# A change to a kernel

A Trainium2 kernel in raw Bass. Each change is traced through the code before it is run; then its result is given, and at the end why.

## The inputs

The reference program's inputs, by name, type and shape:

~~~text
x: float32 [8, 512, 1024]
ctx_512: float32 [8, 512, 256]
L0_ffn_select_weight: float32 [8, 1024, 8]
L0_ffn_select_mean_diff: float32 [8, 1024]
L0_ffn_imp_center: float32 [8]
L0_ffn_imp_slope: float32 [8]
L0_ffn_lora_update: float32 [8, 1024, 8]
L0_ffn_lora_degen: float32 [8, 1024, 8]
L0_ffn_bias_w: float32 [8, 1024]
L0_ffn_debias_w: float32 [8, 1024]
~~~

## The kernel

This version passes the check below. Parts that the changes do not touch are left out, as marked.

~~~python
import concourse.bass as bass
from concourse import mybir
from contextlib import ExitStack
def xattn_ffn(nc: bass.Bass, x, ctx_in, sel_w, sel_mu, imp_center, imp_slope, lora_up, lora_dn,
              bias_w, debias_w, out):
    f32, f16 = mybir.dt.float32, mybir.dt.float16
    ALU = mybir.AluOpType
    ACT = mybir.ActivationFunctionType
    AX = mybir.AxisListType
    P = 128
    B, S, E = x.shape
    CE = ctx_in.shape[2]
    D = 32
    KV = CE // D
    G = E // D // KV
    ST = S // P
    CB = CE // P
    NX, _, NS = sel_w.shape
    EC = E // P
    UNITS = B * KV
    TILES = B * ST
    EPS = 1e-5
    UP = 16.0
    EXP_SCALE = 1.0 / (UP * UP * D ** 0.5)
    SHIFT_UNIT = 4096.0
    NP3 = 3 * D
    STACK = NP3 + 1
    NE = NX * NS
    WC = 2 * NE + NX
    ONE_ROW = 96
    assert NE + NX <= ONE_ROW and G * D == P and S == 512 and NE + NX <= P
    q_scr = nc.dram_tensor("q_split", [B, 2, KV, P, S], f16, kind="Internal").ap()
    k_scr = nc.dram_tensor("k_split", [B, 2, CB, P, S], f16, kind="Internal").ap()
    o_scr = nc.dram_tensor("attended", [B, S, G, KV, D], f32, kind="Internal").ap()
    def wait(eng, sem, count):
        if not isinstance(count, int) or count > 0:
            eng.wait_ge(sem, count)
    with ExitStack() as keep:
        sem = lambda name: keep.enter_context(nc.semaphore(name))
        ident = keep.enter_context(nc.sbuf_tensor("ident", [P, P], f32))
        ones = keep.enter_context(nc.sbuf_tensor("ones", [P, P], f32))
        power = keep.enter_context(nc.sbuf_tensor("power", [P, 1], f32))
        consts_set, ident_set = sem("consts_set"), sem("ident_set")
        SLOTS = 4
        q_stack = keep.enter_context(nc.sbuf_tensor("q_stack", [STACK, SLOTS, G, S], f16))
        k_stack = keep.enter_context(nc.sbuf_tensor("k_stack", [STACK, SLOTS, S], f16))
        q_high = keep.enter_context(nc.sbuf_tensor("q_high", [P, SLOTS, S], f16))
        k_high = keep.enter_context(nc.sbuf_tensor("k_high", [P, SLOTS, S], f16))
        s_in = [sem(f"s_in{i}") for i in range(SLOTS)]
        m_in = [sem(f"m_in{i}") for i in range(SLOTS)]
        rows_set = sem("rows_set")
        def load_unit(sp, u):
            b, h, slot = u // KV, u % KV, u % SLOTS
            c, rows = h * D // P, slice(h * D % P, h * D % P + D)
            sp.dma_start(q_high[:, slot], q_scr[b, 0, h]).then_inc(m_in[slot], 16)
            for g in range(G):
                sp.dma_start(k_high[g * D:(g + 1) * D, slot], k_scr[b, 0, c, rows]).then_inc(m_in[slot], 16)
            for row, part in enumerate((0, 0, 1)):
                sp.dma_start(q_stack[row * D:(row + 1) * D, slot],
                             q_scr[b, part, h].rearrange("(g d) s -> d g s", d=D)).then_inc(s_in[slot], 16)
            for row, part in enumerate((0, 1, 0)):
                sp.dma_start(k_stack[row * D:(row + 1) * D, slot], k_scr[b, part, c, rows]).then_inc(s_in[slot], 16)
        xa0 = keep.enter_context(nc.sbuf_tensor("xa0", [P, ST, E], f32))
        at0 = keep.enter_context(nc.sbuf_tensor("at0", [P, ST, E], f32))
        GROUPS = 3
# ... lines 66 to 68 left out
        kb = lambda name, shape: keep.enter_context(nc.sbuf_tensor(name, shape, f32))
# ... lines 70 to 85 left out
        with ExitStack() as own:
            sb = lambda name, shape, dt: own.enter_context(nc.sbuf_tensor(name, shape, dt))
# ... lines 88 to 96 left out
            q_ps = own.enter_context(nc.psum_tensor("q_ps", [P, 2, KV, P], f32))
            k_ps = own.enter_context(nc.psum_tensor("k_ps", [P, 2, 4, P], f32))
# ... lines 99 to 102 left out
            turned, high_done, low_done = sem("turned"), sem("high_done"), sem("low_done")
            block = own.enter_context(nc.Block())
            def batches(eng, body):
                body(0, False)
                with eng.Fori(1, B - 1) as b:
                    body(b, False)
                body(B - 1, True)
            @block.sync
            def _(sp):
                def load(b, t):
                    n = ST * b + t
                    wait(sp, xn_done, n - ST + 1)
                    wait(sp, turned, n - ST + 1)
                    sp.dma_start(xin[:, t, :], x[bass.ds(b, 1), t * P:(t + 1) * P, :]
                                 .rearrange("o p e -> (o p) e")).then_inc(x_in[t], 16)
                    sp.dma_start(cin[:, t, :], ctx_in[bass.ds(b, 1), t * P:(t + 1) * P, :]
                                 .rearrange("o p e -> (o p) e")).then_inc(x_in[t], 16)
                def store(b, pair):
                    n = ST * b + 2 * pair
                    wait(sp, low_done, 2 * n + 4)
                    cols = slice(2 * pair * P, (2 * pair + 2) * P)
                    sp.dma_start(q_scr[bass.ds(b, 1), :, :, :, cols].rearrange("o l h p s -> p (o l h) s"),
                                 q_parts[:, pair].rearrange("p l h s -> p (l h) s")
                                 ).then_inc(split_out[pair], 16)
                    sp.dma_start(k_scr[bass.ds(b, 1), :, :, :, cols].rearrange("o l h p s -> p (o l h) s"),
                                 k_parts[:, pair].rearrange("p l h s -> p (l h) s")
                                 ).then_inc(split_out[pair], 16)
                def body(b, last):
                    for t in range(ST):
                        if not last:
                            load(b + 1, t)
                        elif t == 0:
                            for pair in range(2):
                                sp.wait_ge(split_out[pair], 32)
                            for u in range(SLOTS):
                                load_unit(sp, u)
                        if t % 2 == 1:
                            store(b, t // 2)
                for t in range(ST):
                    load(0, t)
                for dst, src in ((sel_sb, sel_w), (upd_sb, lora_up), (deg_sb, lora_dn)):
                    sp.dma_start(dst[:].rearrange("p n c s -> p n (c s)"),
                                 src.rearrange("n (p c) s -> p n (c s)", c=EC)).then_inc(w_in, 16)
                sp.dma_start(mu_sb[:], sel_mu.rearrange("n (p c) -> p n c", c=EC)).then_inc(w_in, 16)
                sp.dma_start(deb_sb[:], debias_w.rearrange("n (p c) -> p n c", c=EC)).then_inc(w_in, 16)
                sp.wait_ge(zeroed, 3)
                sp.dma_start(down[NE:NE + NX, :], bias_w).then_inc(w_in, 16)
                sp.dma_start(c_part[0:1, WC:WC + NX], imp_center.rearrange("(o n) -> o n", o=1)).then_inc(w_in, 16)
                sp.dma_start(c_part[0:1, WC + NX:], imp_slope.rearrange("(o n) -> o n", o=1)).then_inc(w_in, 16)
                batches(sp, body)
                for pair in range(2):
                    sp.wait_ge(split_out[pair], 32 * B)
                sp.wait_ge(w_in, 128)
            @block.gpsimd
            def _(pool):
                pool.memset(ident[:], 0.0).then_inc(ident_set, 1)
                pool.memset(ones[:], 1.0).then_inc(consts_set, 1)
                pool.memset(power[:], -0.5).then_inc(consts_set, 1)
                pool.wait_ge(ident_set, 1)
                pool.affine_select(out=ident[:], in_=ident[:], compare_op=ALU.not_equal, fill=1.0,
                                   base=0, pattern=[[-1, P]], channel_multiplier=1
                                   ).then_inc(consts_set, 1)
                pool.memset(c_part[:], 0.0).then_inc(zeroed, 1)
                pool.memset(down[:], 0.0).then_inc(zeroed, 1)
                pool.memset(mix[:], 0.0).then_inc(zeroed, 1)
                for n in range(NX):
                    pool.memset(rank[:, n:n + 1], float(NX - n)).then_inc(zeroed, 1)
                pool.wait_ge(zeroed, 3 + NX)
                pool.memset(down[ONE_ROW:ONE_ROW + 1, :], 1.0).then_inc(zeroed, 1)
                pool.wait_ge(zeroed, 4 + NX)
                pool.memset(k_stack[NP3:STACK], SHIFT_UNIT).then_inc(rows_set, 1)
                pool.wait_ge(rows_set, 1)
                pool.wait_ge(consts_set, 3)
                def body(b, last):
                    for t in range(ST):
                        n, k = ST * b + t, t % 2
                        wait(pool, var_ready, n + 1)
                        wait(pool, xn_done, n - 1)
                        pool.tensor_tensor(rstd[:, k:k + 1], var_eps[:, k:k + 1], power[:], ALU.pow
                                           ).then_inc(rstd_done, 1)
                batches(pool, body)
            @block.vector
            def _(dve):
                def low(out, ps, high, n, which):
                    wait(dve, high_done, 2 * n + 1 + which)
                    dve.scalar_tensor_tensor(out=out, in0=ps, scalar=UP, in1=high, op0=ALU.mult,
                                             op1=ALU.subtract).then_inc(low_done, 1)
                def low_q(n, t):
                    k, pair, cols = t % 2, t // 2 % 2, slice(t % 2 * P, (t % 2 + 1) * P)
                    low(q_parts[:, pair, 1, :, cols], q_ps[:, k], q_parts[:, pair, 0, :, cols], n, 0)
                def low_k(n, t):
                    k, pair, cols = t % 2, t // 2 % 2, slice(t % 2 * P, (t % 2 + 1) * P)
                    low(k_parts[:, pair, 1, :, cols], k_ps[:, k, 0:CB], k_parts[:, pair, 0, :, cols], n, 1)
                def variance(n, t, between):
                    k = t % 2
                    dve.wait_ge(x_in[t % ST], 32 * ((n - t % ST) // ST + 1))
                    dve.bn_stats(stats[:, k, 0, :], xin[:, t % ST, 0:512])
                    dve.bn_stats(stats[:, k, 1, :], xin[:, t % ST, 512:1024]).then_inc(stats_done, 1)
                    dve.wait_ge(stats_done, n + 1)
                    between()
                    dve.bn_aggr(mv[:, k, :], stats[:, k]).then_inc(mv_done, 1)
                def centre(n, t):
                    k = t % 2
                    dve.wait_ge(rstd_done, n + 1)
                    wait(dve, turned, n - 1)
                    dve.tensor_scalar(xn[:, k, :], xin[:, t % ST, :], mv[:, k, 0:1], rstd[:, k:k + 1],
                                      ALU.subtract, ALU.mult).then_inc(xn_done, 1)
                def eps(n, t):
                    k = t % 2
                    dve.wait_ge(mv_done, n + 1)
                    wait(dve, rstd_done, n - 1)
                    dve.tensor_scalar_add(var_eps[:, k:k + 1], mv[:, k, 1:2], EPS).then_inc(var_ready, 1)
                nothing = lambda: None
                def body(b, last):
                    for t in range(ST):
                        n = ST * b + t
                        before = not isinstance(n, int) or n > 0
                        more = not (last and t == ST - 1)
                        if more:
                            variance(n + 1, t + 1, lambda: centre(n, t))
                        else:
                            centre(n, t)
                        if before:
                            low_q(n - 1, t + 3)
                        if more:
                            eps(n + 1, t + 1)
                        if before:
                            low_k(n - 1, t + 3)
                variance(0, 0, nothing)
                eps(0, 0)
                batches(dve, body)
                low_q(TILES - 1, ST - 1)
                low_k(TILES - 1, ST - 1)
            @block.tensor
            def _(pe):
                pe.wait_ge(consts_set, 3)
                def body(b, last):
                    for t in range(ST):
                        n, k = ST * b + t, t % 2
                        pe.wait_ge(xn_done, n + 1)
                        wait(pe, low_done, 2 * n - 2)
                        for h in range(KV):
                            pe.transpose(q_ps[:, k, h, :], xn[:, k, h * P:(h + 1) * P], ident[:])
                        for c in range(CB):
                            ins = pe.transpose(k_ps[:, k, c, :], cin[:, t, c * P:(c + 1) * P], ident[:])
                        ins.then_inc(turned, 1)
                batches(pe, body)
            @block.scalar
            def _(act):
                def body(b, last):
                    for t in range(ST):
                        n, k, pair, half = ST * b + t, t % 2, t // 2, t % 2
                        cols = slice(half * P, (half + 1) * P)
                        act.wait_ge(turned, n + 1)
                        if half == 0:
                            wait(act, split_out[pair], 32 * b)
                        act.activation(q_parts[:, pair, 0, :, cols], q_ps[:, k], ACT.Copy, scale=UP
                                       ).then_inc(high_done, 1)
                        act.activation(k_parts[:, pair, 0, :, cols], k_ps[:, k, 0:CB], ACT.Copy, scale=UP
                                       ).then_inc(high_done, 1)
                batches(act, body)
        with ExitStack() as own:
            sb = lambda name, shape, dt: own.enter_context(nc.sbuf_tensor(name, shape, dt))
            row_max = sb("row_max", [P, 2, G * ST], f32)
            shift = sb("shift", [G * ST, 2, P], f16)
            v_in = sb("v_in", [P, 2, ST, D], f32)
            probs = sb("probs", [P, 2, ST, G, S], f32)
            sums = sb("sums", [P, 2, 2, G, S], f32)
            den_t = sb("den_t", [P, S], f32)
            inv = sb("inv", [P, 2, S // D], f32)
            o_t = sb("o_t", [P, 2, S], f32)
            HALF = KV // 2
            o_all = sb("o_all", [P, 2, S // D, HALF, D], f32)
            s_ps = own.enter_context(nc.psum_tensor("s_ps", [P, G, S], f32))
            st_ps = own.enter_context(nc.psum_tensor("st_ps", [P, 2, S], f32))
            o_ps = own.enter_context(nc.psum_tensor("o_ps", [P, S], f32))
            den_ps = own.enter_context(nc.psum_tensor("den_ps", [P, S], f32))
            shift_in = [sem("shift_in0"), sem("shift_in1")]
            v_sem = [sem("v_in0"), sem("v_in1")]
            a_out = [sem("a_out0"), sem("a_out1")]
            max_scored, reduced, max_turned = sem("max_scored"), sem("reduced"), sem("max_turned")
            shift_made, scored, exped, pv_done = sem("shift_made"), sem("scored"), sem("exped"), sem("pv_done")
            front_done, back_done, den_done = sem("front_done"), sem("back_done"), sem("den_done")
            o_taken, den_taken, inv_made, o_made = sem("o_taken"), sem("den_taken"), sem("inv_made"), sem("o_made")
            block = own.enter_context(nc.Block())
            NSC = ST * G
            AHEAD = 2
            live = lambda u: 0 <= u < UNITS
            @block.gpsimd
            def _(pool):
                def normalise(u):
                    half, h = u // HALF % 2, u % HALF
                    wait(pool, inv_made, u + 1)
                    wait(pool, o_taken, u + 1)
                    wait(pool, a_out[half], 64 * (u // KV))
                    pool.tensor_tensor(o_all[:, half, :, h, :],
                                       o_t[:, u % 2].rearrange("p (a d) -> p a d", d=D),
                                       inv[:, u % 2].unsqueeze(2).to_broadcast([P, S // D, D]),
                                       ALU.mult).then_inc(o_made, 1)
                for u in range(UNITS + 2):
                    if live(u - 1):
                        wait(pool, exped, NSC * u)
                        wait(pool, den_done, u - 2)
                        pool.tensor_tensor(sums[:, (u - 1) % 2, 1], probs[:, (u - 1) % 2, 2],
                                           probs[:, (u - 1) % 2, 3], ALU.add).then_inc(back_done, 1)
                    if live(u - 2):
                        normalise(u - 2)
                    if live(u):
                        wait(pool, exped, NSC * u + NSC // 2)
                        wait(pool, den_done, u - 1)
                        pool.tensor_tensor(sums[:, u % 2, 0], probs[:, u % 2, 0], probs[:, u % 2, 1],
                                           ALU.add).then_inc(front_done, 1)
            @block.sync
            def _(sp):
                def send_shift(u):
                    wait(sp, shift_made, u + 1)
                    sp.dma_start(q_stack[NP3:STACK, u % SLOTS].rearrange("r g s -> r (g s)"),
                                 shift[:, u % 2, :]).then_inc(shift_in[u % 2], 16)
                def load_v(u):
                    wait(sp, pv_done, ST * (u - 1))
                    sp.dma_start(v_in[:, u % 2], ctx_in[u // KV, :, u % KV * D:(u % KV + 1) * D]
                                 .rearrange("(t p) d -> p t d", p=P)).then_inc(v_sem[u % 2], 16)
                def store_half(u):
                    b, half = u // KV, u // HALF % 2
                    wait(sp, o_made, u + 1)
                    for g in range(G):
                        sp.dma_start(o_scr[b, :, g, half * HALF:(half + 1) * HALF, :]
                                     .rearrange("(a c) h d -> c a (h d)", c=D),
                                     o_all[g * D:(g + 1) * D, half].rearrange("c a h d -> c a (h d)")
                                     ).then_inc(a_out[half], 16)
                for u in range(-AHEAD, UNITS + 3):
                    if live(u + 1):
                        load_v(u + 1)
                        send_shift(u + 1)
                    if live(u - 3) and (u - 3) % HALF == HALF - 1:
                        store_half(u - 3)
                    if SLOTS <= u + 3 < UNITS:
                        wait(sp, scored, NSC * u)
                        load_unit(sp, u + 3)
                    if u == UNITS - 1:
                        for half in range(2):
                            sp.wait_ge(a_out[half], 64)
                        for t in range(ST):
                            sp.dma_start(xa0[:, t, :], x_tiles[t]).then_inc(t_in[t], 16)
                            sp.dma_start(at0[:, t, :], a_tiles[t]).then_inc(t_in[t], 16)
                for half in range(2):
                    sp.wait_ge(a_out[half], 64 * B)
            @block.tensor
            def _(pe):
                pe.wait_ge(rows_set, 1)
                def score_rows(u, t):
                    if t == 0:
                        wait(pe, m_in[u % SLOTS], 16 * (G + 1) * (u // SLOTS + 1))
                    wait(pe, reduced, ST * u + t)
                    for g in range(G):
                        rows = slice(g * D, (g + 1) * D)
                        last = pe.matmul(s_ps[:, g, :], q_high[rows, u % SLOTS, t * P:(t + 1) * P],
                                         k_high[rows, u % SLOTS, :], start=True, stop=True)
                    last.then_inc(max_scored, 1)
                def score_keys(u, t, pair):
                    if t == 0 and pair == 0:
                        wait(pe, s_in[u % SLOTS], 96 * (u // SLOTS + 1))
                        wait(pe, shift_in[u % 2], 16 * (u // 2 + 1))
                    for g in (2 * pair, 2 * pair + 1):
                        n = t * G + g
                        wait(pe, exped, NSC * u + n - 1)
                        pe.matmul(st_ps[:, n % 2, :], k_stack[:, u % SLOTS, t * P:(t + 1) * P],
                                  q_stack[:, u % SLOTS, g, :], start=True, stop=True).then_inc(scored, 1)
                def gather(u, t):
                    if t == 0:
                        wait(pe, v_sem[u % 2], 16 * (u // 2 + 1))
                        wait(pe, o_taken, u)
                    wait(pe, exped, NSC * u + G * (t + 1))
                    for g in range(G):
                        last = pe.matmul(o_ps[g * D:(g + 1) * D, :], v_in[:, u % 2, t, :],
                                         probs[:, u % 2, t, g, :], start=(t == 0), stop=(t == ST - 1))
                    last.then_inc(pv_done, 1)
                def denominators(u):
                    wait(pe, front_done, u + 1)
                    wait(pe, back_done, u + 1)
                    wait(pe, shift_made, min(u + 3, UNITS))
                    wait(pe, den_taken, u)
                    for part in range(2):
                        for g in range(G):
                            last = pe.matmul(den_ps[g * D:(g + 1) * D, :], ones[:, 0:D],
                                             sums[:, u % 2, part, g, :], start=(part == 0), stop=(part == 1))
                    last.then_inc(den_done, 1)
                def turn_max(u):
                    wait(pe, reduced, ST * (u + 1))
                    wait(pe, den_taken, u - 2)
                    wait(pe, shift_made, u)
                    pe.transpose(den_ps[0:G * ST, 0:P], row_max[:, u % 2, :], ident[:]).then_inc(max_turned, 1)
                def ffn_weights():
                    pe.wait_ge(reduced, ST * UNITS)
                    pe.wait_ge(prep, 1)
                    for half in range(2):
                        for i in range(4):
                            last = pe.transpose(s_ps[0:NE, half, i * P:(i + 1) * P],
                                                deg_cols[:, 4 * half + i, :], ident[:])
                        last.then_inc(down_turned, 1)
                    pe.wait_ge(prep, 5)
                    pe.matmul(s_ps[:, 2, 0:WC + 2 * NX], ones[:], c_part[:], start=True, stop=True
                              ).then_inc(folded, 1)
                for u in range(-AHEAD, UNITS + 2):
                    for t in range(ST):
                        if live(u + AHEAD):
                            score_rows(u + AHEAD, t)
                        if live(u):
                            score_keys(u, t, 0)
                        if t == 0:
                            if live(u - 1):
                                gather(u - 1, ST - 1)
                        elif live(u):
                            gather(u, t - 1)
                        if t == ST - 1 and live(u - 1):
                            denominators(u - 1)
                        if live(u):
                            score_keys(u, t, 1)
                        if t == 0 and live(u + 1):
                            turn_max(u + 1)
                    if u == UNITS - 1:
                        ffn_weights()
            @block.scalar
            def _(act):
                def ffn_weights():
                    for half in range(2):
                        act.wait_ge(down_turned, half + 1)
                        act.activation(down[0:NE, :].rearrange("m (p c) -> m c p", c=EC)[:, 4 * half:4 * half + 4, :],
                                       s_ps[0:NE, half].rearrange("m (c p) -> m c p", p=P), ACT.Copy
                                       ).then_inc(down_copied, 1)
                    act.wait_ge(folded, 1)
                    act.activation(cst[:], s_ps[:, 2, 0:WC + 2 * NX], ACT.Copy).then_inc(cst_done, 1)
                    act.wait_ge(cst_done, 1)
                    act.activation(neg_slope[:], cst[:, WC + NX:], ACT.Copy, scale=-1.0).then_inc(cst_done, 1)
                def make_shift(u):
                    wait(act, max_turned, u + 1)
                    wait(act, shift_in[u % 2], 16 * (u // 2))
                    act.activation(shift[:, u % 2, :], den_ps[0:G * ST, 0:P], ACT.Copy,
                                   scale=-1.0 / SHIFT_UNIT).then_inc(shift_made, 1)
                for u in range(-1, UNITS):
                    for t in range(ST):
                        if live(u):
                            s = u % 2
                            wait(act, pv_done, ST * (u - 2) + t + 1)
                            wait(act, front_done if t < ST // 2 else back_done, u - 1)
                            for g in range(G):
                                n = t * G + g
                                wait(act, scored, NSC * u + n + 1)
                                act.activation(probs[:, s, t, g, :], st_ps[:, n % 2, :], ACT.Exp,
                                               scale=EXP_SCALE).then_inc(exped, 1)
                        if t == 0 and live(u + 1):
                            make_shift(u + 1)
                ffn_weights()
            @block.vector
            def _(dve):
                def ffn_weights():
                    dve.wait_ge(w_in, 128)
                    dve.wait_ge(zeroed, 4 + NX)
                    for n, w in enumerate((sel_sb, upd_sb)):
                        dve.tensor_copy(w_all[:, :, n * NE:(n + 1) * NE].rearrange("p c (n s) -> p c n s", n=NX),
                                        w[:].rearrange("p n c s -> p c n s"))
                    dve.tensor_copy(deg_cols[:].rearrange("p c (n s) -> p c n s", n=NX),
                                    deg_sb[:].rearrange("p n c s -> p c n s"))
                    dve.tensor_scalar(w_all[:, :, 2 * NE:], mu_sb[:].rearrange("p n c -> p c n"), -2.0, None,
                                      ALU.mult).then_inc(prep, 1)
                    for n, (w, m) in enumerate(((sel_sb, mu_sb), (upd_sb, deb_sb))):
                        dve.tensor_tensor(prod[:, n], w[:].rearrange("p n c s -> p n s c"),
                                          m[:].unsqueeze(2).to_broadcast([P, NX, NS, EC]), ALU.mult)
                    dve.scalar_tensor_tensor(out=prod[:, 2, :, 0, :], in0=mu_sb[:], scalar=-1.0, in1=mu_sb[:],
                                             op0=ALU.mult, op1=ALU.mult).then_inc(prep, 1)
                    dve.wait_ge(prep, 2)
                    for n in range(2):
                        dve.reduce_sum(c_part[:, n * NE:(n + 1) * NE],
                                       prod[:, n].rearrange("p n s c -> p (n s) c"), AX.X).then_inc(prep, 1)
                    dve.reduce_sum(c_part[:, 2 * NE:WC], prod[:, 2, :, 0, :], AX.X).then_inc(prep, 1)
                def largest(u, t):
                    if t == 0:
                        wait(dve, max_turned, u - 1)
                    wait(dve, max_scored, ST * u + t + 1)
                    dve.reduce_max(row_max[:, u % 2, t:G * ST:ST], s_ps[:], AX.X).then_inc(reduced, 1)
                def take_rows(u):
                    wait(dve, pv_done, ST * (u + 1))
                    wait(dve, o_made, u - 1)
                    dve.transpose(o_t[:, u % 2, :], o_ps[:]).then_inc(o_taken, 1)
                def take_denominators(u):
                    wait(dve, den_done, u + 1)
                    wait(dve, inv_made, u)
                    dve.transpose(den_t[:], den_ps[:]).then_inc(den_taken, 1)
                def invert(u):
                    wait(dve, den_taken, u + 1)
                    wait(dve, o_made, u - 1)
                    dve.reciprocal(inv[:, u % 2, :], den_t[:, 0:S:D]).then_inc(inv_made, 1)
                for u in range(-AHEAD, UNITS + 2):
                    if u == UNITS - AHEAD:
                        ffn_weights()
                    for t in range(ST):
                        if live(u + AHEAD):
                            largest(u + AHEAD, t)
                        if t == 0 and live(u - 1):
                            take_rows(u - 1)
                        if t == 1 and live(u - 2):
                            invert(u - 2)
                        if t == ST - 1 and live(u - 1):
                            take_denominators(u - 1)
        with ExitStack() as own:
            sb = lambda name, shape, dt: own.enter_context(nc.sbuf_tensor(name, shape, dt))
            xa = [xa0] + [sb(f"xa{i}", [P, ST, E], f32) for i in range(1, GROUPS)]
            at = [at0, sb("at1", [P, ST, E], f32)]
            y = sb("y", [P, 2, E], f32)
            yT = sb("yT", [P, 2, EC, P], f32)
            x_out = sb("x_out", [P, ST, E], f32)
            mixT = sb("mixT", [P, ST, P], f32)
            stats = sb("stats3", [P, 2, 2, 6], f32)
            mv = sb("mv3", [P, GROUPS, ST, 2], f32)
            var_eps = sb("var_eps3", [P, 2], f32)
            neg_mean = sb("neg_mean", [P, 2], f32)
            rstd = sb("rstd3", [P, GROUPS, ST], f32)
            neg_mr = sb("neg_mr", [P, GROUPS, ST], f32)
            z_sb = sb("z_sb", [P, ST, WC], f32)
            sq = sb("sq", [P, ST, NE], f32)
            rows = sb("rows", [P, 12, ST, NX], f32)
            y_sq = sb("y_sq", [P, 2, ST], f32)
            top = sb("top", [P, 2, ST], f32)
            z_e = sb("z_e", [P, ST, NX], f32)
            x_scale = sb("x_scale", [P, GROUPS, ST], f32)
            skip_part = sb("skip_part", [P, ST], f32)
            y_ps = own.enter_context(nc.psum_tensor("y_ps", [P, 2, EC, P], f32))
            z_ps = own.enter_context(nc.psum_tensor("z_ps", [P, 2, 256], f32))
            mix_ps = own.enter_context(nc.psum_tensor("mix_ps", [P, ST, P], f32))
            r_ps = own.enter_context(nc.psum_tensor("r_ps", [P, E], f32))
            x_summed = sem("x_summed")
            t_out = [sem(f"t_out{i}") for i in range(ST)]
            ln_chain, gate_chain = sem("ln_chain"), sem("gate_chain")
            var_ready, rstd_done, y_done = sem("var_ready3"), sem("rstd_done3"), sem("y_done")
            y_turned, yT_done, z_done = sem("y_turned"), sem("yT_done"), sem("z_done")
            z_read, e_ready, e_done, mix_done = sem("z_read"), sem("e_ready"), sem("e_done"), sem("mix_done")
            mix_turned, mixT_done, r_done, final = sem("mix_turned"), sem("mixT_done"), sem("r_done"), sem("final")
            block = own.enter_context(nc.Block())
            def steps(eng, body):
                for q in range(B + 1):
                    body(q, q % GROUPS, q < B, q > 0)
            o_tiles = out.rearrange("b (t p) e -> (b t) p e", p=P)
            @block.sync
            def _(sp):
                def load(q, k, t):
                    n = ST * q + t
                    wait(sp, x_summed, n - 2 * ST + 1)
                    sp.dma_start(xa[k][:, t, :], x_tiles[n]).then_inc(t_in[ST * k + t], 16)
                    sp.dma_start(at[q % 2][:, t, :], a_tiles[n]).then_inc(t_in[ST * k + t], 16)
                def store(q, t):
                    n = ST * q + t
                    sp.wait_ge(final, n + 1)
                    sp.dma_start(o_tiles[n],
                                 x_out[:, t, :]).then_inc(t_out[t], 16)
                def body(q, k, more, before):
                    following = more and not (isinstance(q, int) and q == B - 1)
                    if following:
                        for t in range(ST - 1):
                            load(q + 1, (k + 1) % GROUPS, t)
                    if before and not (isinstance(q, int) and q == 1):
                        store(q - 2, ST - 1)
                    if following:
                        load(q + 1, (k + 1) % GROUPS, ST - 1)
                    if before:
                        for t in range(ST - 1):
                            store(q - 1, t)
                steps(sp, body)
                store(B - 1, ST - 1)
                for t in range(ST):
                    sp.wait_ge(t_out[t], 16 * B)
            @block.gpsimd
            def _(pool):
                def add(q, k, t):
                    wait(pool, t_in[ST * k + t], 32 * (q // GROUPS + 1))
                    pool.tensor_tensor(xa[k][:, t, :].rearrange("p (h g d) -> p h g d", h=KV, g=G),
                                       xa[k][:, t, :].rearrange("p (h g d) -> p h g d", h=KV, g=G),
                                       at[q % 2][:, t, :].rearrange("p (g h d) -> p h g d", h=KV, g=G),
                                       ALU.add).then_inc(x_summed, 1)
                for t in range(ST):
                    add(0, 0, t)
                def body(q, k, more, before):
                    for t in range(ST):
                        if more:
                            n = ST * q + t
                            wait(pool, var_ready, n + 1)
                            pool.tensor_tensor(rstd[:, k, t:t + 1], var_eps[:, t % 2:t % 2 + 1], power[:],
                                               ALU.pow).then_inc(rstd_done, 1)
                            wait(pool, rstd_done, 2 * n + 1)
                            pool.tensor_tensor(neg_mr[:, k, t:t + 1], rstd[:, k, t:t + 1],
                                               neg_mean[:, t % 2:t % 2 + 1], ALU.mult).then_inc(rstd_done, 1)
                    if q + 1 < B:
                        for t in range(ST):
                            add(q + 1, (k + 1) % GROUPS, t)
                steps(pool, body)
            @block.tensor
            def _(pe):
                def turn(q, t):
                    n = ST * q + t
                    wait(pe, y_done, n + 1)
                    wait(pe, yT_done, n - 1)
                    for c in range(EC):
                        last = pe.transpose(y_ps[:, t % 2, c, :], y[:, t % 2, c:E:EC], ident[:])
                    last.then_inc(y_turned, 1)
                def project(q, t):
                    n = ST * q + t
                    wait(pe, yT_done, n + 1)
                    if t % 2 == 0:
                        wait(pe, z_read, ST // 2 * q + t // 2)
                    for c in range(EC):
                        last = pe.matmul(z_ps[:, t % 2, 0:WC], yT[:, t % 2, c, :], w_all[:, c, :],
                                         start=(c == 0), stop=(c == EC - 1))
                    last.then_inc(z_done, 1)
                def turn_mix(q):
                    wait(pe, mix_done, q + 1)
                    wait(pe, mixT_done, q)
                    for t in range(ST):
                        last = pe.transpose(mix_ps[:, t, :], mix[:, t, :], ident[:])
                    last.then_inc(mix_turned, 1)
                def result(q, t):
                    n = ST * q + t
                    wait(pe, mixT_done, q + 1)
                    wait(pe, final, n)
                    for half in range(2):
                        last = pe.matmul(r_ps[:, half * 512:(half + 1) * 512], mixT[:, t, :],
                                         down[:, half * 512:(half + 1) * 512], start=True, stop=True)
                    last.then_inc(r_done, 1)
                def body(q, k, more, before):
                    following = more and not (isinstance(q, int) and q == B - 1)
                    if not before:
                        turn(q, 0)
                        turn(q, 1)
                        project(q, 0)
                        turn(q, 2)
                        project(q, 1)
                    if before:
                        turn_mix(q - 1)
                        result(q - 1, 0)
                    if more:
                        turn(q, 3)
                        project(q, 2)
                    if before:
                        result(q - 1, 1)
                    if following:
                        turn(q + 1, 0)
                    if more:
                        project(q, 3)
                    if before:
                        result(q - 1, 2)
                    if following:
                        turn(q + 1, 1)
                        project(q + 1, 0)
                    if before:
                        result(q - 1, 3)
                    if following:
# ... lines 657 to 660 left out
            def _(act):
                def normalise(q, k, t):
                    n = ST * q + t
                    wait(act, rstd_done, 2 * n + 2)
                    wait(act, y_turned, n - 1)
                    act.activation(y[:, t % 2, :], xa[k][:, t, :], ACT.Identity, scale=rstd[:, k, t:t + 1],
                                   bias=neg_mr[:, k, t:t + 1]).then_inc(y_done, 1)
                def copy_yT(q, t):
                    n = ST * q + t
                    wait(act, y_turned, n + 1)
                    wait(act, z_done, n - 1)
                    act.activation(yT[:, t % 2], y_ps[:, t % 2], ACT.Copy).then_inc(yT_done, 1)
                def body(q, k, more, before):
                    following = more and not (isinstance(q, int) and q == B - 1)
                    after = (k + 1) % GROUPS
                    if not before:
                        normalise(q, k, 0)
                        normalise(q, k, 1)
                        copy_yT(q, 0)
                        normalise(q, k, 2)
                        copy_yT(q, 1)
                        normalise(q, k, 3)
                        copy_yT(q, 2)
                    if before:
                        wait(act, mix_turned, q)
                        act.activation(mixT[:], mix_ps[:], ACT.Copy).then_inc(mixT_done, 1)
                    if following:
                        normalise(q + 1, after, 0)
                    if more:
                        copy_yT(q, 3)
                    if following:
                        normalise(q + 1, after, 1)
                        copy_yT(q + 1, 0)
                        normalise(q + 1, after, 2)
                    if more:
                        wait(act, e_ready, q + 1)
                        act.activation(z_e[:], rows[:, 7], ACT.Exp).then_inc(e_done, 1)
                    if following:
                        copy_yT(q + 1, 1)
                        normalise(q + 1, after, 3)
                        copy_yT(q + 1, 2)
                steps(act, body)
            @block.vector
            def _(dve):
                LN = 2
                ARGS, GATE = 7, 15
                def moments(q, k, t):
                    n, s = ST * q + t, t % 2
                    wait(dve, x_summed, n + 1)
                    dve.bn_stats(stats[:, s, 0, :], xa[k][:, t, 0:512])
                    dve.bn_stats(stats[:, s, 1, :], xa[k][:, t, 512:1024]).then_inc(ln_chain, 1)
                    dve.wait_ge(ln_chain, LN * n + 1)
                    dve.bn_aggr(mv[:, k, t, :], stats[:, s]).then_inc(ln_chain, 1)
                    dve.wait_ge(ln_chain, LN * n + 2)
                    wait(dve, rstd_done, 2 * n - 2)
                    dve.tensor_scalar(neg_mean[:, s:s + 1], mv[:, k, t, 0:1], -1.0, None, ALU.mult)
                    dve.tensor_scalar_add(var_eps[:, s:s + 1], mv[:, k, t, 1:2], EPS).then_inc(var_ready, 1)
                def read_z(q, pair):
                    n = ST * q + 2 * pair
                    wait(dve, mix_done, q)
                    wait(dve, z_done, n + 2)
                    dve.tensor_tensor(z_sb[:, 2 * pair:2 * pair + 2, :], z_ps[:, :, 0:WC],
                                      cst[:, 0:WC].unsqueeze(1).to_broadcast([P, 2, WC]), ALU.subtract
                                      ).then_inc(z_read, 1)
                row = lambda j: rows[:, j]
                over = lambda v: v.unsqueeze(1).to_broadcast([P, ST, NX])
                each = lambda v: v.unsqueeze(2).to_broadcast([P, ST, NX])
                def linker(q, done):
                    count = [done]
                    def link(ins):
                        count[0] += 1
                        ins.then_inc(gate_chain, 1)
                        dve.wait_ge(gate_chain, GATE * q + count[0])
                    return link, count
                def scores(q, k):
# ... lines 736 to 749 left out
                    dve.tensor_scalar_min(row(7), row(6), 87.0).then_inc(e_ready, 1)
                    assert count[0] == ARGS, count
                def gates(q, k):
                    link, count = linker(q, ARGS)
# ... lines 754 to 767 left out
                    dve.tensor_tensor(mix[:, :, 0:NE].rearrange("p t (n s) -> p t n s", n=NX),
                                      z_sb[:, :, NE:2 * NE].rearrange("p t (n s) -> p t n s", n=NX),
                                      mix[:, :, NE:NE + NX].unsqueeze(3).to_broadcast([P, ST, NX, NS]),
                                      ALU.mult).then_inc(mix_done, 1)
                    assert count[0] == GATE, count
                def finish(q, k, t):
                    n = ST * q + t
                    wait(dve, r_done, n + 1)
                    wait(dve, t_out[t], 16 * q)
                    dve.scalar_tensor_tensor(out=x_out[:, t, :], in0=xa[k][:, t, :],
                                             scalar=x_scale[:, k, t:t + 1], in1=r_ps[:], op0=ALU.mult,
                                             op1=ALU.add).then_inc(final, 1)
                def body(q, k, more, before):
                    following = more and not (isinstance(q, int) and q == B - 1)
                    after, last = (k + 1) % GROUPS, (k - 1) % GROUPS
                    if not before:
                        for t in range(ST):
                            moments(q, k, t)
# ... lines 786 to 789 left out
                    if following:
                        moments(q + 1, after, 1)
                    if before:
                        finish(q - 1, last, 0)
                    if following:
                        moments(q + 1, after, 2)
                    if before:
                        finish(q - 1, last, 1)
                    if following:
                        moments(q + 1, after, 3)
                    if more:
                        read_z(q, 1)
                        scores(q, k)
                    if before:
                        finish(q - 1, last, 2)
                    if more:
                        gates(q, k)
                    if before:
                        finish(q - 1, last, 3)
                steps(dve, body)
_INS = ['x', 'ctx_512', 'L0_ffn_select_weight', 'L0_ffn_select_mean_diff', 'L0_ffn_imp_center',
        'L0_ffn_imp_slope', 'L0_ffn_lora_update', 'L0_ffn_lora_degen', 'L0_ffn_bias_w',
        'L0_ffn_debias_w']
def kernel(**inputs):
# ... lines 814 to 819 left out
    for name in _INS:
        a = _np.ascontiguousarray(inputs[name])
        arrays[f"in_{name}_dram"] = a
        args.append(nc.dram_tensor(f"in_{name}_dram", a.shape, _mybir.dt.from_np(a.dtype), kind="ExternalInput").ap())
    args.append(nc.dram_tensor("out_0_dram", inputs['x'].shape, _mybir.dt.float32, kind="ExternalOutput").ap())
# ... lines 825 to 828 left out
~~~

## The check

Each version is built for the chip and then run in the instruction-level simulator with its race detector on. The run must end, and the outputs must be finite and agree with the reference within bounds. A version can fail by a data race, a semaphore race, a deadlock, NaN or inf, wrong values, a read of memory that it has not written, or a refusal by the build. The simulator fills memory that was never written with NaN and refuses most reads of bytes that still belong to an earlier tile. The race detector takes semaphore waits and drains, with what follows from them, as order. Queue order serves between TensorE's matmuls and transposes, except in the row-tile case below; on another engine it does not order a compute instruction's write after an earlier compute instruction's read, whatever the distance. It also counts as data races, when nothing orders them, two engines on one PSUM bank and 32-partition quadrant, reads included; two matmuls from different row tiles of one tiling mode into one bank and quadrant; and two Pool instructions in which different Q7 cores both read or both write the same 16 partitions, the cores being counted from each operand's start partition. A wait on an engine's compute instruction covers its earlier compute instructions. Most reads of SBUF or PSUM bytes last written under another tensor's name are refused, padding included.

## Change 1, to the kernel above

~~~diff
--- before.py
+++ after.py
@@ -263,6 +263,7 @@
                 batches(act, body)
         with ExitStack() as own:
             sb = lambda name, shape, dt: own.enter_context(nc.sbuf_tensor(name, shape, dt))
+            BANKS = 3
             row_max = sb("row_max", [P, 2, G * ST], f32)
             shift = sb("shift", [G * ST, 2, P], f16)
             v_in = sb("v_in", [P, 2, ST, D], f32)
@@ -274,9 +275,8 @@
             HALF = KV // 2
             o_all = sb("o_all", [P, 2, S // D, HALF, D], f32)
             s_ps = own.enter_context(nc.psum_tensor("s_ps", [P, G, S], f32))
-            st_ps = own.enter_context(nc.psum_tensor("st_ps", [P, 2, S], f32))
+            st_ps = own.enter_context(nc.psum_tensor("st_ps", [P, BANKS, S], f32))
             o_ps = own.enter_context(nc.psum_tensor("o_ps", [P, S], f32))
-            den_ps = own.enter_context(nc.psum_tensor("den_ps", [P, S], f32))
             shift_in = [sem("shift_in0"), sem("shift_in1")]
             v_sem = [sem("v_in0"), sem("v_in1")]
             a_out = [sem("a_out0"), sem("a_out1")]
@@ -288,6 +288,11 @@
             NSC = ST * G
             AHEAD = 2
             live = lambda u: 0 <= u < UNITS
+            PLACES, MAX_PLACE, DEN_PLACE = NSC + 2, G, NSC - 1
+            place = lambda n: n + (n >= MAX_PLACE) + (n + 1 >= DEN_PLACE)
+            score_at = {place(n): n for n in range(NSC)}
+            assert PLACES % BANKS == 0 and MAX_PLACE not in score_at and DEN_PLACE not in score_at
+            bank_of = lambda at: at % BANKS
             @block.gpsimd
             def _(pool):
                 def normalise(u):
@@ -359,14 +364,22 @@
                         last = pe.matmul(s_ps[:, g, :], q_high[rows, u % SLOTS, t * P:(t + 1) * P],
                                          k_high[rows, u % SLOTS, :], start=True, stop=True)
                     last.then_inc(max_scored, 1)
+                def bank_free(u, at):
+                    step, before = (u, at - BANKS) if at >= BANKS else (u - 1, at - BANKS + PLACES)
+                    if before == MAX_PLACE:
+                        wait(pe, shift_made, min(step + 2, UNITS))
+                    elif before == DEN_PLACE:
+                        wait(pe, den_taken, min(step, UNITS))
+                    else:
+                        wait(pe, exped, min(NSC * step + score_at[before] + 1, NSC * UNITS))
                 def score_keys(u, t, pair):
                     if t == 0 and pair == 0:
                         wait(pe, s_in[u % SLOTS], 96 * (u // SLOTS + 1))
                         wait(pe, shift_in[u % 2], 16 * (u // 2 + 1))
                     for g in (2 * pair, 2 * pair + 1):
                         n = t * G + g
-                        wait(pe, exped, NSC * u + n - 1)
-                        pe.matmul(st_ps[:, n % 2, :], k_stack[:, u % SLOTS, t * P:(t + 1) * P],
+                        bank_free(u, place(n))
+                        pe.matmul(st_ps[:, bank_of(place(n)), :], k_stack[:, u % SLOTS, t * P:(t + 1) * P],
                                   q_stack[:, u % SLOTS, g, :], start=True, stop=True).then_inc(scored, 1)
                 def gather(u, t):
                     if t == 0:
@@ -380,18 +393,17 @@
                 def denominators(u):
                     wait(pe, front_done, u + 1)
                     wait(pe, back_done, u + 1)
-                    wait(pe, shift_made, min(u + 3, UNITS))
+                    bank_free(u + 1, DEN_PLACE)
                     wait(pe, den_taken, u)
                     for part in range(2):
                         for g in range(G):
-                            last = pe.matmul(den_ps[g * D:(g + 1) * D, :], ones[:, 0:D],
+                            last = pe.matmul(st_ps[g * D:(g + 1) * D, bank_of(DEN_PLACE), :], ones[:, 0:D],
                                              sums[:, u % 2, part, g, :], start=(part == 0), stop=(part == 1))
                     last.then_inc(den_done, 1)
                 def turn_max(u):
                     wait(pe, reduced, ST * (u + 1))
-                    wait(pe, den_taken, u - 2)
-                    wait(pe, shift_made, u)
-                    pe.transpose(den_ps[0:G * ST, 0:P], row_max[:, u % 2, :], ident[:]).then_inc(max_turned, 1)
+                    bank_free(u - 1, MAX_PLACE)
+                    pe.transpose(st_ps[0:G * ST, bank_of(MAX_PLACE), 0:P], row_max[:, u % 2, :], ident[:]).then_inc(max_turned, 1)
                 def ffn_weights():
                     pe.wait_ge(reduced, ST * UNITS)
                     pe.wait_ge(prep, 1)
@@ -437,7 +449,7 @@
                 def make_shift(u):
                     wait(act, max_turned, u + 1)
                     wait(act, shift_in[u % 2], 16 * (u // 2))
-                    act.activation(shift[:, u % 2, :], den_ps[0:G * ST, 0:P], ACT.Copy,
+                    act.activation(shift[:, u % 2, :], st_ps[0:G * ST, bank_of(MAX_PLACE), 0:P], ACT.Copy,
                                    scale=-1.0 / SHIFT_UNIT).then_inc(shift_made, 1)
                 for u in range(-1, UNITS):
                     for t in range(ST):
@@ -448,7 +460,7 @@
                             for g in range(G):
                                 n = t * G + g
                                 wait(act, scored, NSC * u + n + 1)
-                                act.activation(probs[:, s, t, g, :], st_ps[:, n % 2, :], ACT.Exp,
+                                act.activation(probs[:, s, t, g, :], st_ps[:, bank_of(place(n)), :], ACT.Exp,
                                                scale=EXP_SCALE).then_inc(exped, 1)
                         if t == 0 and live(u + 1):
                             make_shift(u + 1)
@@ -487,7 +499,7 @@
                 def take_denominators(u):
                     wait(dve, den_done, u + 1)
                     wait(dve, inv_made, u)
-                    dve.transpose(den_t[:], den_ps[:]).then_inc(den_taken, 1)
+                    dve.transpose(den_t[:], st_ps[:, bank_of(DEN_PLACE), :]).then_inc(den_taken, 1)
                 def invert(u):
                     wait(dve, den_taken, u + 1)
                     wait(dve, o_made, u - 1)
~~~

### Trace

1. The hunks in order.
 - `BANKS = 3` is added.
 - `st_ps` grows to `[P, BANKS, S]` and `den_ps` goes.
 - `PLACES, MAX_PLACE, DEN_PLACE`, `place`, `score_at`, an assert and `bank_of` appear.
 - PE gains `bank_free`, which waits on `shift_made`, `den_taken` or `exped`. `score_keys` uses it and `bank_of(place(n))` in place of `n % 2`.
 - `denominators` loses its `shift_made` wait and writes `st_ps` at `DEN_PLACE`. `turn_max` loses its waits on `den_taken` and `shift_made` and writes `st_ps[0:16, ...]` at `MAX_PLACE`.
 - ACT `make_shift`, the ACT exp and DVE `take_denominators` read the new banks.

2. Shapes. `G * D == P` gives G = 4, S = 512 and ST = 4, so NSC = 16. PSUM holds `s_ps` (4 banks), `st_ps` (3) and `o_ps` (1), which is 8 banks of 2 KiB. The Trainium skill's PSUM page gives 8 banks, so the space fits exactly. Each `st_ps[:, i, :]` is 512 fp32, one whole bank, and no matmul crosses one.

3. Numbers. PLACES = 18, MAX_PLACE = 4, DEN_PLACE = 15. `place` sends n = 0..3 to 0..3, n = 4..13 to 5..14, 14 to 16 and 15 to 17. `score_at` has neither 4 nor 15, and 18 % 3 = 0, so the assert holds. The maximum uses bank 1 and the denominators bank 0.

4. Does PE issue in place order? In step u, t = 0 gives n = 0,1, then gather(u-1,3), n = 2,3, then `turn_max(u + 1)` as place 4. t = 1 gives places 5..8 and t = 2 gives 9..12. t = 3 gives 13,14, then gather, `denominators(u - 1)` as place 15, then 16,17. The sequence is 0..17 in order. ACT does n = 0..3, `make_shift(u + 1)`, then n = 4..15, which is the same order.

5. A middle step of `bank_free(u, at)`.
 - at 0: before = 15 of u-1. That holds denominators(u-2), whose take is number u-1. The wait is `den_taken >= u-1`, exact.
 - at 1: before = 16, n = 14, `exped >= 16(u-1)+15`. at 2: `exped >= 16u`.
 - at 3: `16u+1`. at 4, called as `bank_free(u - 1, MAX_PLACE)` inside `turn_max(u)`, so step u for unit u+1: before = 1, `16u+2`.
 - at 5 and 6: `16u+3`, `16u+4`.
 - at 7: before = 4, `shift_made >= u+2`, which is the copy for unit u+1, exact.
 - at 15: before = 12, n = 11, `exped >= 16u+12`. at 16: n = 12, `16u+13`. at 17: n = 13, `16u+14`.
 Every reader of a bank is passed before its next writer in the steady state.

6. First trips. Loop -1 runs `turn_max(0)` into bank 1 with a negative count, so no wait. The next writer of bank 1 is n = 1 of unit 0. Its `bank_free(0, 1)` asks `exped >= -1`, which the helper drops. Does anything keep it from overwriting the maximum before `make_shift(0)` reads it? `score_keys(0,0,0)` first executes `wait(pe, shift_in[u % 2], 16 * (u // 2 + 1))`, that is 16. That DMA is issued by `send_shift(0)` after `wait(sp, shift_made, u + 1)`. The chain ACT, SP, DMA, PE orders the read before the write.

7. Place 15 is empty in step 0, since unit -1 is not live. Place 0 of step 1 then asks `den_taken >= 0`, no wait, while bank 0 really last held n = 11 of unit 0. PE already passed `exped >= 13` for place 16 of step 0. That count covers n = 11, so the hole is filled.

8. Last trips. In step UNITS-1 no `turn_max` runs, so place 7 waits `shift_made >= UNITS`, already true. Bank 1 really held n = 1. Place 5 had waited `exped >= 16u+3`, past n = 1's exp, so the write is ordered. In loop UNITS, `denominators(UNITS-1)` has `exped` capped at 16·UNITS. Bank 0 there last held denominators(UNITS-2), and the kept `wait(pe, den_taken, u)` with u = UNITS-1 covers its take. No count exceeds what is ever incremented.

9. Removed waits. `wait(pe, shift_made, u)` in `turn_max(u)` protected shift u-1's read. Place 7 of step u-2 now waits for `shift_made >= u`. For u = 1 the chain of step 6 does it. `den_taken` in `turn_max` served only the shared bank. The `shift_made` wait in `denominators` also guarded only that bank: `row_max` is guarded by DVE's `max_turned` wait, and `shift` by ACT's `shift_in` wait. Both remain.

10. Can the new waits close a cycle? Place 0 of u needs DVE `take_denominators(u-2)` in DVE loop u-1. It stands behind `largest(u+1,3)`, whose PE work is in PE loop u-1, and behind `take_rows(u-2)` and `invert(u-3)`. Those need PE gather(u-2,3) in loop u-1, earlier takes, and `o_made` up to u-3, that is Pool's `normalise(u-4)`. That Pool work needs `exped` up to 16(u-2) in its own loop, and stores of much older units. Nothing points to PE loop u or later.

11. Place 7 of u needs `make_shift(u+1)`. ACT must finish exps 0..3 of u, issued at places 0..3. It also needs `max_turned` from place 4 and the `shift_in` of unit u-1, which SP sends in its loop u-2. ACT's exps at t = 0 need front(u-2) and gather(u-2,0), both from older loops. Place 15 needs n = 11 exped and `back_done >= u`. ACT at t = 2 needs `back_done >= u-1`, from Pool loop u-1, whose `normalise(u-3)` rests on DVE loop u-1. All are earlier, so no deadlock appears.

12. Two engines on one bank? The PSUM page makes even read against read a collision. Bank 0: ACT reads n = 11, PE waits for it, writes the denominators, DVE reads after `den_done`, and PE waits `den_taken` before place 0. ACT's next read of bank 0 follows `scored`. In bank 1 only ACT reads. DVE and ACT never hold one bank unordered.

13. Accumulation. The part 0 matmuls start each column quadrant of bank 0 and part 1 adds. No other PE write to bank 0 lies between them, because both parts sit in one loop. A start clears only its own quadrant by the PSUM page, so group g does not disturb another. All writers of `st_ps` have K = 97 or 128 from partition 0, so the row tile does not vary. The 32-row `score_rows` matmuls go to `s_ps` only.

14. Names and legality. Each read of `st_ps` follows a PE write under that name: 16 partitions by 128 columns for the shift, and the whole bank for the denominators, through four groups of 32 partitions. Engines and dtypes are as before. Semaphore increments are unchanged and each counter still has one incrementing engine. `shift_in` stays serialised by `make_shift`'s wait. The parts left out (partly body, gates, kernel, scores) do not hold any of the changed lines.

15. Weighing. The riskiest new access is n = 1 of unit 0 overwriting the first maximum in bank 1 with its own wait dropped, closed by `wait(pe, shift_in[u % 2], 16 * (u // 2 + 1))`. The irregular ends of steps 7 and 8 close through earlier `exped` waits on PE and, for the last denominators, through the kept `wait(pe, den_taken, u)`. No fault stands; the forecast is a pass.

Verdict before the run: it passes the check (chance of passing: 94 in 100).

### Result

The version passed the check. It also gave the right result on a Trainium2 chip.

## Why change 1 passed

A near version failed with a data race:

~~~text
PsumBankConflict: PSUM bank conflict (core 0): PE WRITE(st_ps) and the earlier DVE READ(st_ps) both use PSUM bank 4, partitions 0-31, and nothing orders them: the earlier instruction is DVE instruction #678 and engine PE is only synchronized with DVE instructions through #677.
Prior Instruction I-12236 : DVE StreamTranspose wait:S[inv_made]>=62 out=[dt.float32@den_t_set:[[512, 128], [1, 512]]] in=[dt.float32@st_ps_set:[[1536, 128], [1, 512]]]  update:S[den_taken]++1
[cut]
~~~

From that version to this one:

~~~diff
--- before.py
+++ after.py
@@ -395,4 +395,5 @@
                     wait(pe, back_done, u + 1)
                     bank_free(u + 1, DEN_PLACE)
+                    wait(pe, den_taken, u)
                     for part in range(2):
                         for g in range(G):
~~~

The easiest place to break is the last denominator write. Place 15 lies in bank 0, and `bank_free(u + 1, DEN_PLACE)` waits only for the exp of n = 11. While scores still run, place 0 of step u waits `den_taken >= u - 1`, so `denominators(u - 1)` finds the previous take done. In loop UNITS no `score_keys` runs. The `exped` count is capped at `NSC * UNITS`, and bank 0 last held `denominators(UNITS - 2)`. Only `wait(pe, den_taken, u)`, with u = UNITS - 1, orders the DVE transpose of that unit before the new PE write.

The near version lacks exactly this line. Its message names the DVE transpose with `S[inv_made]>=62`, which is `take_denominators(62)`, and bank 4, which is bank 0 of `st_ps` after the four of `s_ps`. The PE instruction is not identified; it is likely the first matmul of `denominators(63)`, with UNITS = 64, a value not printed. The deciding rule, from the message and the PSUM page of the Trainium skill, is that two engines on one bank and quadrant need an order.

The first maximum in bank 1 is held by the `shift_in` wait before n = 1.

The trace in hindsight. The forecast was right. Step 8 decided it: it takes the last trip apart, sees that the `exped` wait is capped and credits "the kept `wait(pe, den_taken, u)`", the very line whose absence made the near version fail. The place numbers and counts of steps 3, 5, 7 and 9 come out the same on a recount. Step 15 ranks the first maximum in bank 1 as riskiest, yet the run of the near version shows the weaker spot was the tail in step 8. The pass settles the deadlock doubts of steps 10 and 11 for the simulator, and the separate chip run gave the right result too. No step rested on left-out lines.

To carry over. When several uses rotate through shared PSUM banks and each write waits only for the previous place's reader, recount the first and last trips, where missing places change which reader last held the bank and drop the waits that covered it.
